# A change to a kernel

A Trainium2 kernel in raw Bass. Each change is traced through the code before it is run; then its result is given, and at the end why.

## The inputs

From the reference program:

~~~python
kernel_name = 'mk_adaln_d1_jaxref_r4_5ee368'
~~~

The reference program's inputs, by name, type and shape:

~~~text
L0_attn_x: float32 [4, 512, 512]
L0_attn_wq: float32 [512, 3072]
L0_attn_wkv_a: float32 [512, 192]
L0_attn_wkv_b: float32 [128, 4096]
L0_attn_wo: float32 [2048, 512]
L0_ffn_wa: float32 [512, 16]
L0_ffn_rg: float32 [16, 512, 256]
L0_ffn_rgb: float32 [16, 256]
L0_ffn_rw1: float32 [16, 512, 256]
L0_ffn_rb1: float32 [16, 256]
L0_ffn_rw2: float32 [16, 256, 512]
L0_ffn_rb2: float32 [16, 512]
L0_ffn_sg: float32 [2, 512, 256]
L0_ffn_sgb: float32 [2, 256]
L0_ffn_sw1: float32 [2, 512, 256]
L0_ffn_sb1: float32 [2, 256]
L0_ffn_sw2: float32 [2, 256, 512]
L0_ffn_sb2: float32 [2, 512]
L0_c: float32 [4, 512]
L0_wmod: float32 [512, 3072]
~~~

## The kernel

This version passes the check below. Parts that the changes do not touch are left out, as marked.

~~~python
from contextlib import ExitStack
import numpy as np
import concourse.bass as bass
from concourse import mybir
ALU = mybir.AluOpType
ACT = mybir.ActivationFunctionType
AX = mybir.AxisListType
F32 = mybir.dt.float32
F32R = mybir.dt.float32r
BF16 = mybir.dt.bfloat16
I32 = mybir.dt.int32
U32 = mybir.dt.uint32
B, S, D = 4, 512, 512
H, NOPE, ROPE, VD, LORA = 16, 128, 64, 128, 128
E, SH, F = 16, 2, 256
P = 128
DC = D // P
FC = F // P
TB = S // P
# ... lines 20 to 30 left out
class Chain:
    def __init__(self, eng, sem, base=0):
        self.eng, self.sem, self.base, self.n = eng, sem, base, 0
# ... lines 34 to 36 left out
    def wait(self):
        self.n += 1
        self.eng.wait_ge(self.sem, self.base + self.n)
class Kernel:
    def __init__(self, nc, ctx, ins, out):
        self.nc, self.ctx, self.out = nc, ctx, out
# ... lines 43 to 46 left out
        self.wqk_d = d("wqk_d", [H, P, 2, DC, P], F32)
        self.hT_d = d("hT_d", [B, P, DC, 2, S], F32)
        self.cT_d = d("cT_d", [B, P, 2, S], F32)
        self.kpe_d = d("kpe_d", [B, P, 2, S], F32)
        self.c_d = d("c_d", [B, P, TB, 2, P], F32)
        self.qpe_d = d("qpe_d", [B, H * HALF // P, P, P // HALF, S], F32)
        self.mhl_d = d("mhl_d", [H // 2, P, 2, 2, D], F32)
# ... lines 54 to 57 left out
        self.h2_d = d("h2_d", [B * S, D], F32)
        self.h2T_d = d("h2T_d", [P, DC, 2, S], F32)
        self.y_d = d("y_d", [NBLK * PB, D], F32)
        self.ident = self.sb("ident", [P, P], F32)
    def sb(self, name, shape, dt, ctx=None):
        return (ctx or self.ctx).enter_context(self.nc.sbuf_tensor(name, shape, dt))
    def ps(self, name, shape, dt, ctx):
        return ctx.enter_context(self.nc.psum_tensor(name, shape, dt))
    def sem(self, name):
# ... lines 67 to 73 stand in the diff
def split3(nc, out, pairs):
    last = None
# ... lines 76 to 80 left out
class Front:
    def __init__(self, K, ctx):
        sb = lambda n, s, d: K.sb(n, s, d, ctx)
        self.x0 = sb("f_x0", [P, TB, D], F32)
        self.mask = sb("f_mask", [P, S], BF16)
# ... lines 86 to 96 left out
    def stats(self, nc, dve, b, x, seen):
# ... lines 98 to 103 left out
        dve.sem_inc(self.step_v, 1)
# ... lines 105 to 117 left out
class Batch:
# ... lines 119 to 122 left out
        self.cv = K.sb("a_cv", [P, TB, 2, P], F32R, ctx)
        self.wqk = K.sb("a_wqk", [P, 2, 2, DC, P], F32R, ctx)
# ... lines 125 to 131 left out
        self.K = K
    def load_w(self, sp, g, u):
        sp.dma_start(self.wqk[:, u].rearrange("p s c n -> p (s c n)").bitcast(F32),
                     self.K.wqk_d[bass.ds(g % H, 1)].rearrange("a p s c n -> p (a s c n)")).then_inc(self.w_in[u], 16)
# ... lines 136 to 147 left out
    def stored(self, eng):
        for u in range(2):
            eng.wait_ge(self.out_h[u], 16 * (B // 2 + 1 - u))
            eng.wait_ge(self.out_q[u], 16 * (B * TB // 2 + 1))
            eng.wait_ge(self.out_s[u], 32 * (H // 2))
        self.latents_stored(eng)
    def latents_stored(self, eng):
        eng.wait_ge(self.out_k, 16 * (P // HALF + 1) * B)
        eng.wait_ge(self.out_c, 16 * B)
# ... lines 157 to 170 left out
def stage_front(K, N, X, A, W, modcol):
    nc = K.nc
    NQ = H * ROPE
    NC = LORA + ROPE
    GH = P // HALF
    NG = H // GH
    KST = 16 * (GH + 1)
    FEW = B - 1
    assert NG == TB == DC == 4 and ROPE + ROPE == P and 1 + FEW * (NG + 1) == H
# ... lines 180 to 184 left out
    with ExitStack() as ctx:
        sb = lambda n, s, d: K.sb(n, s, d, ctx)
        wpe = sb("p_wpe", [P, DC, 2, NG, 2, P], F32R)
        wc = sb("p_wc", [P, DC, 2, 2 * P], F32R)
        hT = [sb("p_hT", [P, DC, 2, S], F32R), A.hT[:, 0]]
        ck_ = sb("p_ck", [P, 2, 2, S], F32R)
        cr_ = sb("p_cr", [P, TB, 2, P], F32R)
        qs = sb("p_qs", [P, 2, 4, S], F32R)
        mc = sb("p_mc", [P, 2, 2, DC], F32)
        xs = [X.x0, N.x]
        hf = N.acc[:, 0:2]
        cf = N.acc[:, 2]
        kr = N.acc[:, 3]
        qc = N.t[:, :, :].rearrange("p (a b) n -> p a b n", a=2)
        qr = N.h[:, :, :].rearrange("p (a b) n -> p a b n", a=2)
        tab = N.rows
        cs, csg = N.t[0:B, 0], N.t[0:B, 1]
        maskf = N.acc[:, 3, 0:P]
        ck = lambda b, n: A.cT[:, 0] if b == FEW and n == 0 else ck_[:, n]
# ... lines 204 to 211 stand in the diff
        w_in, wc_in, t_in, w_hi, w_lo = (K.sem("p_w_in"), K.sem("p_wc_in"), X.t_in, K.sem("p_w_hi"), K.sem("p_w_lo"))
        x_n, x_t, mc_ok = X.x_n, K.sem("p_x_t"), K.sem("p_mc_ok")
        h_hi, h_full, h_lo = K.sem("p_h_hi"), K.sem("p_h_full"), K.sem("p_h_lo")
# ... lines 215 to 232 left out
        def sync(sp, late):
# ... lines 234 to 253 left out
            def store_h(b):
                sp.wait_ge(h_hi, b * DC + DC)
# ... lines 256 to 273 left out
            sp.dma_start(K.ident[:, :], K.ins["c_const"][0]).then_inc(const_in, 16)
# ... lines 275 to 286 left out
            sp.dma_start(N.rows[:, :, :], K.ins["c_rope"].rearrange("a p n -> p a n")).then_inc(t_in, 16)
# ... lines 288 to 291 left out
            for b in range(FEW):
                if b + 2 < B:
                    sp.wait_ge(x_t, b * DC + DC)
# ... lines 295 to 311 left out
            for u in range(2):
                sp.wait_ge(out_s[u], 32 * (H // 2))
# ... lines 314 to 332 left out
        def gpsimd(pool):
# ... lines 334 to 344 left out
            nc.gpsimd.memset(X.mask[:, 0:S - P], 0.0).then_inc(mask_z, 1)
            pool.wait_ge(mask_in, 16)
            nc.gpsimd.tensor_copy(X.mask[:, S - P:S], maskf).then_inc(mask_z, 1)
            pool.wait_ge(const_in, 16)
            nc.gpsimd.tensor_copy(X.one[:, :], K.ident[:, :]).then_inc(mask_z, 1)
# ... lines 350 to 357 left out
        def scalar(act):
            def h_high(b, c):
                v = b % 2
                act.wait_ge(x_t, b * DC + c + 1)
                if c == 0:
                    act.wait_ge(mc_ok, b + 1)
                act.wait_ge(out_h[v], b // 2 * 16 + 16)
                nc.scalar.activation(hT[v][:, c, 0], px[:, c % 2], ACT.Identity, bias=mc[:, v, 0, c:c + 1],
                                     scale=mc[:, v, 1, c:c + 1]).then_inc(h_hi, 1)
            def q_high(b, g):
                act.wait_ge(rot, b * NG + g + 2)
                act.wait_ge(out_q[g % 2], (b * 2 + g // 2) * 16 + 16)
                nc.scalar.activation(qs[:, g % 2, 0::2], qr[:, g % 2], ACT.Copy).then_inc(q_hi, 1)
            def take(h):
                act.wait_ge(tr, h + 1)
                nc.scalar.activation(W.wqT[:, :], pw, ACT.Copy).then_inc(ev, 1)
                nc.scalar.activation(W.kvT[:, :], pm[:, 0:KVD], ACT.Copy).then_inc(ev, 1)
            def high(h):
# ... lines 376 to 379 left out
                nc.scalar.activation(W.hl[:, u, 0], pw, ACT.Copy).then_inc(s_hi, 1)
                nc.scalar.activation(W.ml[:, u, 0], pm, ACT.Copy).then_inc(s_hi, 1)
            def latents(b):
# ... lines 383 to 385 left out
                nc.scalar.activation(ck(b, 0)[:, 0], pc[:, 0], ACT.Copy).then_inc(c_hi, 1)
            def rope_key(b):
                act.wait_ge(k_rot, b + 1)
                nc.scalar.activation(ck(b, 1)[:, 0], kr, ACT.Copy).then_inc(k_hi, 1)
            def turned(b):
# ... lines 391 to 393 left out
                nc.scalar.activation(cr(b)[:, :, 0], pc[:, 0].rearrange("p (t n) -> p t n", t=TB), ACT.Copy).then_inc(r_hi, 1)
            for u in range(2):
                act.sem_inc(out_h[u], 16)
                act.sem_inc(out_q[u], 16)
            act.sem_inc(out_k, KST)
            act.sem_inc(out_c, 16)
# ... lines 400 to 402 left out
            nc.scalar.activation(wc[:, :, 0, 0:P], wcst[:, :, 0:LORA], ACT.Copy).then_inc(w_hi, 1)
            for e in range(2):
                part = wcst[:, :, LORA + e:NC:2]
                for i in range(2):
                    o = P + (e * 2 + i) * HALF
                    nc.scalar.activation(wc[:, :, 0, o:o + HALF], part, ACT.Copy).then_inc(w_hi, 1)
# ... lines 409 to 415 left out
            for c in range(DC):
                for e in range(2):
                    nc.scalar.activation(wpe[:, c, 0, :, e].rearrange("p g (h r) -> p g h r", r=HALF),
                                         wst[:, c, e::2].rearrange("p (g h r) -> p g h r", h=GH, r=HALF),
                                         ACT.Copy).then_inc(w_hi, 1)
# ... lines 421 to 440 left out
        def last_query(act):
            act.wait_ge(rot, B * NG + 1)
            act.wait_ge(out_q[1], B * NG // 2 * 16)
            nc.scalar.activation(qs[:, 1, 0::2], qr[:, 1], ACT.Copy).then_inc(q_hi, 1)
        def vector(dve):
# ... lines 446 to 453 left out
            def h_whole_low(b, c):
                v = b % 2
                dve.wait_ge(h_hi, b * DC + c + 1)
# ... lines 457 to 466 left out
            def mod_row(v):
# ... lines 468 to 477 left out
                dve.sem_inc(mod_ok, 1)
            def latents(b):
                dve.wait_ge(c_hi, b + 1)
                nc.vector.tensor_tensor(ck(b, 0)[:, 1], pc[:, 0], ck(b, 0)[:, 0].bitcast(F32), ALU.subtract).then_inc(c_lo, 1)
            def rope_key(b):
# ... lines 483 to 486 left out
                nc.vector.tensor_tensor(qc[0:ROPE, 1, 0], pc[ROPE:P, 1], tab[ROPE:P, 3], ALU.mult).then_inc(k_rd, 1)
# ... lines 488 to 503 left out
            dve.sem_inc(q_rd, 2)
            for credit in (r_lo, k_rd, rot):
                dve.sem_inc(credit, 1)
# ... lines 507 to 563 left out
        def tensor(pe):
            def x_trans(b, c):
                if b or c >= 2:
                    pe.wait_ge(h_full, b * DC + c - 1)
                for t in range(TB):
                    m = nc.tensor.transpose(px[:, c % 2, t * P:(t + 1) * P], xs[b % 2][:, t, c * P:(c + 1) * P], K.ident[:, :])
                m.then_inc(x_t, 1)
# ... lines 571 to 573 left out
            def latent(b, n):
# ... lines 575 to 578 left out
                product(pc[:, n], b, lambda c, s: wc[:, c, s, n * P:(n + 1) * P]).then_inc(cp, 1)
# ... lines 580 to 663 left out
            pe.wait_ge(s_lo, 2 * H)
# ... lines 665 to 672 left out
class SecondNorm:
    def __init__(self, K, ctx):
        self.K = K
        sb = lambda n, s, d: K.sb(n, s, d, ctx)
        self.acc = sb("n_acc", [P, TB, D], F32)
# ... lines 678 to 680 left out
        self.rows = sb("n_rows", [P, 4, D], F32)
# ... lines 682 to 703 left out
    def cleared(self):
        for i in range(TB):
            self.K.nc.gpsimd.memset(self.acc[:, i], 0.0).then_inc(self.acc_used, 1)
    def load(self, pool, b):
        K = self.K
# ... lines 709 to 711 left out
    def steps(self, pool, b):
        K, nc, tt = self.K, self.K.nc, self.K.nc.gpsimd.tensor_tensor
        ch = self.chain
        x, t, h = self.x, self.t, self.h
        def tiles(out, a, b_, op, sem):
            for i in range(TB):
                ins = tt(out[:, i:i + 1], a[:, i:i + 1], b_(i), op)
                if sem is ch.sem:
                    ins.then_inc(sem, 1)
                    ch.n += 1
            if sem is ch.sem:
# ... lines 723 to 725 left out
        row = lambda v: lambda i: self.rows[:, v:v + 1].broadcast_to([P, 1, D])
        tile_of = lambda src: lambda i: src[:, i:i + 1]
        tiles(t, self.acc, row(0), ALU.mult, ch.sem)
# ... lines 729 to 739 left out
        pool.dma_start(K.h2_d[b * S:(b + 1) * S].rearrange("(t p) n -> p t n", p=P), h[:, :, :]).then_inc(self.h2_out, 16)
        tiles(t, h, lambda i: self.b2[:, :].unsqueeze(1).broadcast_to([P, 1, D]), ALU.add, ch.sem)
        tiles(t, t, row(3), ALU.mult, ch.sem)
        tiles(x, x, tile_of(t), ALU.add, ch.sem)
# ... lines 744 to 750 stand in the diff
        dve.wait_ge(self.dch, TB)
        dve.sem_inc(freed, 1)
    def last_stats(self, i):
        self.K.nc.vector.bn_stats(self.st[:, i], self.x[:, i]).then_inc(self.dch, 1)
    def last_var(self, dve):
        dve.wait_ge(self.dch, 2 * TB)
        dve.sem_inc(self.step, 1)
# ... lines 758 to 769 left out
    def last_modulated(self, dve, h, v, op, n, done=None):
        for i in range(TB):
            dve.wait_ge(self.dch, n * TB + i + 1)
            ins = self.K.nc.vector.tensor_tensor(h[:, i], h[:, i], self.rows[:, v], op).then_inc(self.dch, 1)
        if done is not None:
            dve.wait_ge(self.dch, (n + 2) * TB)
            dve.sem_inc(done, 1)
# ... lines 777 to 785 left out
    def stats(self, dve, n):
        nc = self.K.nc
        dve.wait_ge(self.dch, n * (2 * TB) + TB)
        dve.sem_inc(self.step, 1)
# ... lines 790 to 793 left out
def stage_attention(K, N, X, A, front, rotated, mask_z):
    nc = K.nc
    front_sync, front_gpsimd, front_scalar, front_vector, front_tensor, last_query, last_rows = front
    PAIRS = H // 2
# ... lines 798 to 801 left out
    with ExitStack() as ctx:
        sb = lambda n, s, d: K.sb(n, s, d, ctx)
        hT, cT, kpe, cv = A.hT, A.cT, A.kpe, A.cv
        wqk, qpe, rw, w_in, q_in, raw_in = A.wqk, A.qpe, A.rw, A.w_in, A.q_in, A.raw_in
        qT = sb("a_qT", [P, 2, S], F32R)
# ... lines 807 to 813 left out
        oT = sb("a_oT", [P, 2, 2, S], F32R)
        stat = sb("a_stat", [P, 4, TB], F32)
        nmax, rsum, rinv = stat[:, 0], stat[:, 1], stat[:, 2]
# ... lines 817 to 825 stand in the diff
        b_in = [K.sem("a_b_in0"), K.sem("a_b_in1")]
        landed_h = K.sem("a_landed_h")
# ... lines 828 to 836 left out
        sp_hi, sp_lo = K.sem("a_sp_hi"), K.sem("a_sp_lo")
        step_d = K.sem("a_step_d")
# ... lines 839 to 844 stand in the diff
        groups = [(psT[:, 0], slice(0, 4 * P), [(0, 0)]),
                  (psT[:, 1], slice(OFF[3], OFF[3] + 4 * P), [(3, 0), (1, P)]),
                  (psX[:, 0:2 * P], slice(OFF[2], OFF[2] + 2 * P), [(2, 0)])]
        HALF_ = [(slice(0, 2 * P), [(0, 0, 2), (1, 0, 1)]), (slice(2 * P, S), [(0, 2, 2), (1, 1, 2), (2, 0, 2), (3, 0, 1)])]
# ... lines 849 to 855 stand in the diff
                for v in range(2):
                    pair(m * 2 + v, v, 4, False, phase, n)
            for i in range(4):
                pair(i, i % 2, i, False, 0, None)
            QB = PAIRS // 2
            if not norms:
                with eng.Fori(2, DBL[0]) as m:
# ... lines 863 to 869 stand in the diff
                    two(m, 0)
                two(QB, 0)
                two(QB + 1, 0, 0)
                with eng.Fori(QB + 2, 2 * QB) as m:
# ... lines 874 to 884 stand in the diff
        def chunks(g, u, phase):
            if phase == 1:
                return [(0, 2 * g - EARLY), (1, 2 * g - EARLY + 1)]
            return [(u, g + (EXTRA if phase else 0))]
        with nc.Block() as block:
            @block.sync
            def _(sp):
# ... lines 892 to 894 left out
                def load_m(n, v):
                    sp.dma_start(mh[:, v].rearrange("p u s n -> p (u s n)").bitcast(F32),
                                 K.mhl_d[bass.ds(n % PAIRS, 1)].rearrange("a p u s n -> (a p) (u s n)")).then_inc(mh_in[v], 16)
# ... lines 898 to 952 left out
                with sp.Fori(2, DBL[0] - 1) as m:
                    four(m, 4, 0)
# ... lines 955 to 961 stand in the diff
                             K.w1s_d[E].rearrange("p c s n -> p (c s n)")).then_inc(K.shared_in, 16)
                four(B * H // 4 - 1, 4, 2, True)
                for b in range(2):
                    sp.wait_ge(ws_out[b], 32 * ((B * H + EXTRA) // 2 + 1))
            @block.gpsimd
            def _(pool):
# ... lines 968 to 975 left out
                def load_c(b):
                    pool.dma_start(cv[:, :, :, :].rearrange("p t s n -> p (t s n)").bitcast(F32),
# ... lines 978 to 997 left out
                pool.sem_inc(landed_h, 1)
                pool.wait_ge(b_in[1], 32)
                pool.sem_inc(landed, 1)
                for b in range(1, B):
                    pool.wait_ge(pv, H * b)
                    load_c(b)
                    if b + 1 < B:
                        pool.wait_ge(qp, H * b)
                        pool.wait_ge(sc, 4 * H * b)
                        load(b + 1)
                    pool.wait_ge(c_in, 16 * b)
                    pool.sem_inc(landed_c, 1)
                    pool.wait_ge(ac, b * (PAIRS * TB) + TB)
# ... lines 1011 to 1013 left out
                    if b + 1 < B:
                        pool.wait_ge(h_in[(b + 1) % 2], 16 * (b // 2 + 1))
                        pool.sem_inc(landed_h, 1)
                        pool.wait_ge(b_in[(b + 1) % 2], 32 * (b // 2 + 1))
                        pool.sem_inc(landed, 1)
# ... lines 1019 to 1021 left out
                pool.dma_start(N.h[:, :, :], K.h2_d[0:S].rearrange("(t p) n -> p t n", p=P)).then_inc(K.rows_in, 16)
                pool.wait_ge(N.loaded, 16 * SH + 32 * B)
            @block.scalar
            def _(act):
                def first_low(g):
                    act.wait_ge(sc, g * 4 + 2)
                    nc.scalar.activation(pr[0], score_low, ACT.Copy).then_inc(lw, 1)
# ... lines 1029 to 1033 left out
                def shares(g):
                    act.wait_ge(rc, g + 1)
                    for i in range(TB):
                        nc.scalar.activation(pr[i], pr[i], ACT.Copy, scale=rinv[:, i:i + 1]).then_inc(nr, 1)
                def q_high(g):
                    act.wait_ge(qp, g + 1)
                    nc.scalar.activation(qT[:, 0], psX[:, :], ACT.Copy, scale=SCALE).then_inc(q_hi, 1)
                def o_high(n, half, bank=psY[:, :]):
                    act.wait_ge(pv, n * 2 + half + 1)
                    nc.scalar.activation(oT[:, :, 0, HALF_[half][0]], two_of(bank), ACT.Copy).then_inc(o_hi, 1)
                def p_high(g, u):
                    for k, (src, dst, _) in enumerate(groups):
                        act.wait_ge(pt, g * 3 + k + 1)
                        nc.scalar.activation(pT[:, u, 0, dst], src, ACT.Copy).then_inc(p_hi, 1)
                def split_high(b, i):
                    act.wait_ge(raw_in[b], (i // 2) * 48 + 48)
                    act.wait_ge(ws_out[b], (i // 2) * 32 + 32)
                    nc.scalar.activation(ws[:, b, 0], rw[:, b], ACT.Copy).then_inc(sp_hi, 1)
# ... lines 1052 to 1076 left out
                for b in range(2):
                    act.sem_inc(ws_out[b], 32)
                q_high(0)
                last_query(act)
                run(act, pair)
                for half in range(2):
                    o_high(B * PAIRS - 1, half, (psY if half == 0 else psX)[:, :])
            @block.vector
            def _(dve):
                dve.sem_inc(p_lo, 1)
                front_vector(dve)
                for landed_ in (landed_h, landed, landed_c):
                    dve.sem_inc(landed_, 1)
                dve.sem_inc(o_lo, 1)
                dve.sem_inc(ac, TB)
                dve.wait_ge(mask_z, 2)
                def softmax(g, between):
                    for i in range(TB):
# ... lines 1095 to 1097 left out
                        dve.sem_inc(step_d, 1)
                        w = (i + 1) * P
                        rest_of = mask[:, S - w:S] if i else pr[0]
# ... lines 1101 to 1112 left out
                def q_low(g):
                    dve.wait_ge(q_hi, g + 1)
                    nc.vector.scalar_tensor_tensor(out=qT[:, 1], in0=psX[:, :], scalar=SCALE, in1=qT[:, 0].bitcast(F32),
                                                   op0=ALU.mult, op1=ALU.subtract).then_inc(q_lo, 1)
                def o_low(n, half, bank=psY[:, :]):
# ... lines 1118 to 1128 left out
                def add_out(n, t, src=psZ[:, :]):
                    dve.wait_ge(ot, n * 4 + t + 2)
                    dve.wait_ge(N.acc_used, n // PAIRS * TB + t + 1)
                    dve.wait_ge(ac, n * 4 + t + 1)
                    nc.vector.tensor_tensor(acc[:, t], src, acc[:, t], ALU.add).then_inc(ac, 1)
                def pair(n, v, early, last, phase, norm):
                    for u in range(2):
# ... lines 1136 to 1154 left out
                        if first and not last:
                            add_out(n - 1, 3, psY[:, :])
# ... lines 1157 to 1159 left out
                        if norm is not None:
# ... lines 1161 to 1165 left out
                add_out(*rest[0], ends[0])
                for half in range(2):
                    o_low(B * PAIRS - 1, half, (psY if half == 0 else psX)[:, :])
                for i, (n, t) in enumerate(rest):
# ... lines 1170 to 1176 stand in the diff
            def _(pe):
                def qproj(g, u, transposed):
                    pe.wait_ge(landed_h, g // H + 1)
                    pe.wait_ge(w_in[u], (g // 2) * 16 + 16)
                    pe.wait_ge(p_lo, transposed * 3 + 1)
                    h_ = lambda c, s: hT[:, bass.ds((g // H) % 2, 1), c, s].rearrange("p a n -> p (a n)")
                    split3(nc, psX[:, :], [(wqk[:, u, 0, c], wqk[:, u, 1, c], h_(c, 0), h_(c, 1))
                                           for c in range(DC)]).then_inc(qp, 1)
                def scores(g, u):
                    pe.wait_ge(landed, g // H + 1)
                    pe.wait_ge(q_lo, g + 1)
                    pe.wait_ge(q_in[u], (g // 2) * 16 + 16)
                    both = lambda src: src[:, bass.ds((g // H) % 2, 1), :, 0:P].rearrange("p a s n -> p (a s) n")
# ... lines 1190 to 1192 left out
                    nc.tensor.matmul(score[0], qT[:, 1, 0:P], cT[:, bass.ds((g // H) % 2, 1), 0, 0:P].rearrange("p a n -> p (a n)"),
                                     start=False, stop=False)
                    nc.tensor.matmul(score[0], X.one[:, :], mask[:, S - P:S], start=False, stop=True).then_inc(sc, 1)
                    for i in range(1, TB):
# ... lines 1197 to 1199 left out
                        k_ = lambda src, s: src[:, bass.ds((g // H) % 2, 1), s, 0:w].rearrange("p a n -> p (a n)")
# ... lines 1201 to 1205 left out
                def values(n, half, bank=psY[:, :], ahead=0):
                    pe.wait_ge(landed_c, n // PAIRS + 1)
# ... lines 1208 to 1224 left out
                def transposes(g):
                    pe.wait_ge(nr, g * 4 + 4)
                    for k, (dst, _, parts) in enumerate(groups):
                        for j, o in parts:
                            for i in range(j, TB):
                                m = nc.tensor.transpose(dst[:, o + (i - j) * P:o + (i - j + 1) * P],
                                                        pr[i][:, j * P:(j + 1) * P], K.ident[:, :])
# ... lines 1232 to 1239 left out
                def pair(n, v, early, last, *_):
                    for u in range(2):
# ... lines 1242 to 1254 left out
                        if early:
                            if u:
                                output(n - 1, 1 - v, 2)
                                if not last:
                                    output(n - 1, 1 - v, 3, psY[:, :], 1)
                            else:
                                output(n - 1, 1 - v, 0)
                                values(n - 1, 1)
# ... lines 1263 to 1268 stand in the diff
                mod(0, range(DC // 2))
                pe.wait_ge(*rotated)
# ... lines 1271 to 1280 stand in the diff
    LAST = B - 1
    RS = 3
# ... lines 1283 to 1289 left out
    with ExitStack() as ctx:
        sb = lambda n, s, d, c=ctx: K.sb(n, s, d, c)
        w2 = sb("s_w2", [P, SH, FC, 2, D], F32R)
        ring1 = sb("s_ring1", [P, B, DC, 2, S], F32R)
        ring2 = sb("s_ring2", [P, RS, FC, 2, D], F32R)
        hT = ring1
        yT = ring2[:, 1:RS].rearrange("p r f s n -> p (r f) s n")
# ... lines 1297 to 1300 left out
        with ExitStack() as own:
            lt = sb("s_lt", [2 * E, S], F32, own)
# ... lines 1303 to 1314 left out
        two = sb("s_two", [2 * E, E], F32)
# ... lines 1316 to 1327 left out
        bt = N.acc
        h3 = N.h
        small = N.rows[:, 0, 0:NS]
        braw = N.rows[0:48, 1:3]
        xg = N.rows
# ... lines 1333 to 1352 left out
        before = small[:, E:E + E * E].rearrange("p (e f) -> p e f", f=E)
        blk, blk1 = (small[:, E + E * E:E + E * E + n] for n in (NBLK, NK))
        line = small[:, NS - P:NS]
        gb4 = N.h
        total = [N.rows, N.acc, N.t, N.x]
# ... lines 1358 to 1364 stand in the diff
        pr, pn = pl[:, NT * E:2 * NT * E], pl[:, 0:E]
        py = pl[:, 0:FC * PB]
        pgf = pg[:, :, :, :].rearrange("p a b n -> p (a b) n")
        final = {LAST: [po[:, 0], po[:, 1], px[:, :], pl[:, :]], 2: [pg[:, 0, 0], pg[:, 0, 1], pg[:, 1, 0], pg[:, 1, 1]]}
        sem = lambda n: K.sem("s_" + n)
        many = lambda n, c: [K.sem(f"s_{n}{i}") for i in range(c)]
# ... lines 1371 to 1376 stand in the diff
        gate, up, ge, y_ok, y_hi, y_lo = sem("gate"), sem("up"), sem("ge"), sem("y_ok"), sem("y_hi"), sem("y_lo")
        sh_o, so_ok, base_ok = sem("sh_o"), sem("so_ok"), sem("base_ok")
# ... lines 1379 to 1381 left out
        pre1_in, pre2_in, rw1_in, rw2_in = many("pre1_in", RS), many("pre2_in", RS), many("rw1_in", RS), many("rw2_in", RS)
        landed1, landed2 = sem("landed1"), sem("landed2")
# ... lines 1384 to 1393 left out
        spot = lambda c, b: po[:, 1] if b in (1, 2) and c % 2 else (px[:, :] if b else pgf[:, c])
        def blocks(eng, step):
            for u in range(XS):
                step(0, u)
            with eng.Fori(1, JL - 1) as j:
# ... lines 1399 to 1409 left out
        with nc.Block() as block:
            @block.sync
            def _(sp):
                def rows(b, s):
                    sp.dma_start(hx[:, s], K.h2_d[b * S:(b + 1) * S].rearrange("(t p) n -> p t n", p=P)).then_inc(hx_in[s], 16)
                def weights(dst1, dst2, e, s1, s2):
                    if dst1 is not None:
                        sp.dma_start(dst1.rearrange("p c s n -> p (c s n)").bitcast(F32),
                                     K.w1s_d[e].rearrange("p c s n -> p (c s n)")).then_inc(s1, 16)
                    if dst2 is not None:
# ... lines 1420 to 1429 left out
                sp.dma_start(bst[0:SH], K.ins["L0_ffn_sgb"]).then_inc(wa_in, 16)
                sp.dma_start(bst[SH:2 * SH], K.ins["L0_ffn_sb1"]).then_inc(wa_in, 16)
# ... lines 1432 to 1437 stand in the diff
                for e in range(SH):
                    weights(None, w2[:, e], E + e, None, sw2_in[e])
# ... lines 1440 to 1446 left out
                sp.dma_start(K.h2_d[LAST * S:B * S].rearrange("(t p) n -> p t n", p=P), h3[:, :, :]).then_inc(h3_out, 16)
# ... lines 1448 to 1464 left out
                sp.sem_inc(landed1, 1)
                sp.wait_ge(pre2_in[0], 16)
                sp.sem_inc(landed2, 1)
# ... lines 1468 to 1470 left out
                for e in (1, 2):
                    sp.wait_ge(pre1_in[e], 16)
                    sp.sem_inc(landed1, 1)
                    sp.wait_ge(pre2_in[e], 16)
                    sp.sem_inc(landed2, 1)
# ... lines 1476 to 1499 stand in the diff
                             K.h2T_d.rearrange("p c s n -> p (c s n)")).then_inc(late_in, 16)
# ... lines 1501 to 1515 left out
            def _(pool):
# ... lines 1517 to 1520 left out
                pool.wait_ge(x_t, LAST * DC)
# ... lines 1522 to 1557 left out
            def _(act):
                def h_high(b, c):
                    act.wait_ge(x_t, turn(c, b) + 1)
                    nc.scalar.activation(hT[:, b, c, 0], spot(c, b), ACT.Copy).then_inc(h_hi, 1)
                def logits(b):
                    act.wait_ge(lg, b + 1)
                    src = px if b == LAST else po[:, 0]
                    nc.scalar.activation(lt[:, :], src[0:2 * E, :], ACT.Copy).then_inc(lt_ok, 1)
                def gelu(b, m):
# ... lines 1567 to 1572 left out
                    nc.scalar.activation(ys[:, m % 2], pg[:, m % 2, 0], ACT.Gelu, bias=bT[:, m % FC, m // FC:m // FC + 1]).then_inc(ge, 1)
                def y_high(b, m):
                    act.wait_ge(y_ok, place_of[b] * NU + m + 1)
                    nc.scalar.activation(yT[:, m, 0], ys[:, m % 2], ACT.Copy).then_inc(y_hi, 1)
                def affinity():
                    act.wait_ge(lg_t, B)
                    nc.scalar.activation(af, pl[:, 0:NT * E].rearrange("p (t e) -> p t e", e=E), ACT.Sigmoid).then_inc(sig, 1)
                for c in range(DC):
                    h_high(0, c)
                act.wait_ge(wa_in, 48)
                act.wait_ge(wa_zero, 1)
                nc.scalar.activation(wa[:, :, 0:E], waf[:, :, :], ACT.Copy).then_inc(wa_hi, 1)
                for m in range(2):
                    h_high(1 + m, 0)
                    h_high(1 + m, 1)
# ... lines 1588 to 1591 left out
                    h_high(1 + m, 2)
                    h_high(1 + m, 3)
                gelu(0, 2)
                logits(0)
                h_high(LAST, 0)
                y_high(0, 2)
                logits(1)
                h_high(LAST, 1)
                gelu(0, 3)
                logits(2)
                h_high(LAST, 2)
                h_high(LAST, 3)
# ... lines 1604 to 1609 left out
                def one_hot(k, u):
                    nc.scalar.activation(oh[:, u], sel[:, bass.ds(k, 1)].broadcast_to([P, P]), ACT.Copy).then_inc(oh_ok, 1)
                def x_high(k, u):
                    act.wait_ge(tr, k + 1)
                    nc.scalar.activation(xT[:, u % 2, 0], px[:, :].rearrange("p (c n) -> p c n", c=DC), ACT.Copy).then_inc(x_hi, 1)
# ... lines 1615 to 1617 left out
                nc.scalar.activation(eT[32:32 + E].rearrange("p u s f n -> p (u s f n)"), braw[32:32 + E].rearrange("p a n -> p (a n)"),
                                     ACT.Copy).then_inc(bs_hi, 1)
# ... lines 1620 to 1623 left out
                def step(j, u):
# ... lines 1625 to 1634 left out
                    nc.scalar.activation(y2[:, u % 2], pg[:, u % 2, 0, 0:F], ACT.Gelu).then_inc(eg, 1)
# ... lines 1636 to 1638 left out
                    nc.scalar.activation(eT[:, u % 2, 0], py.rearrange("p (f n) -> p f n", f=FC), ACT.Copy).then_inc(e_hi, 1)
                blocks(act, step)
                def scaled(i):
# ... lines 1642 to 1645 left out
                    nc.scalar.activation(at[:, i % NA], got[i % NG][:, i % (NG // 2) * TOP], ACT.Copy, scale=wt[:, 0, t:t + 1]).then_inc(a_ok, 1)
# ... lines 1647 to 1660 left out
            def _(dve):
# ... lines 1662 to 1665 left out
                def h_low(b, c):
                    dve.wait_ge(h_hi, turn(c, b) + 1)
# ... lines 1668 to 1704 left out
                def ranked():
# ... lines 1706 to 1713 left out
                    dve.sem_inc(rk_ok, 1)
# ... lines 1715 to 1735 left out
                def tables():
# ... lines 1737 to 1741 left out
                    ch.after(v.tensor_reduce(bef[:, 1], cmp[:, :, RS - 1::RS], AX.X, ALU.add))
                    ch.after(v.tensor_scalar(bef[:, 0], bef[:, 0], float(E - 1), None, ALU.min))
                    ch.after(v.tensor_scalar(be1[:, :], bef[:, 0], 1.0, None, ALU.add))
                    ch.after(v.scalar_tensor_tensor(out=slot[:, :], in0=bef[:, 1], scalar=-float(RS), in1=bef[:, 0],
# ... lines 1746 to 1752 left out
                    dve.sem_inc(tab_ok, 1)
# ... lines 1754 to 1759 left out
                tt_(two[:, :], K.ident[0:2 * E, 0:E], K.ident[0:2 * E, E:2 * E], ALU.add)
                for c in range(DC):
# ... lines 1762 to 1767 stand in the diff
                dve.wait_ge(bias_ok, 1)
                h_low(1, 0)
# ... lines 1770 to 1777 left out
                dve.wait_ge(x_t, DC)
# ... lines 1779 to 1821 left out
                def rows(k, j, u):
# ... lines 1823 to 1834 left out
                def step(j, u):
# ... lines 1836 to 1839 left out
                    tt_(y2[:, u % 2], pg[:, u % 2, 0, F:2 * F], y2[:, u % 2], ALU.mult).then_inc(em, 1)
# ... lines 1841 to 1849 left out
                    if isinstance(j, int) and j == JL - 1:
# ... lines 1851 to 1854 left out
                        if u == TB - 1:
                            dve.sem_inc(base3, 1)
# ... lines 1857 to 1922 left out
            def _(pe):
                def x_trans(b, c):
                    n = turn(c, b)
                    if n >= 6:
                        pe.wait_ge(h_lo, n if b == LAST and c else n - 1)
                    src = N.h if b in (0, LAST) else hx[:, b % 2]
                    for t in range(TB):
                        m = nc.tensor.transpose(spot(c, b)[:, t * P:(t + 1) * P], src[:, t, c * P:(c + 1) * P], K.ident[:, :])
                    m.then_inc(x_t, 1)
# ... lines 1932 to 2010 left out
                def order():
# ... lines 2012 to 2018 left out
                    r.then_inc(ranks, 1)
# ... lines 2020 to 2028 stand in the diff
                        pe.wait_ge(wa_in, 48)
                        for f in range(FC):
                            t = nc.tensor.transpose(po[:, 0, f * 2 * SH:(f + 1) * 2 * SH], bst[:, f * P:(f + 1) * P],
                                                    K.ident[0:2 * SH, 0:2 * SH])
                        t.then_inc(bias_t, 1)
                    pe.wait_ge(hx_in[1 - m], 16)
                    x_trans(1 + m, 0)
                    x_trans(1 + m, 1)
                    first_(0, m, 1, up)
                    x_trans(1 + m, 2)
                    x_trans(1 + m, 3)
# ... lines 2040 to 2045 left out
                x_trans(LAST, 0)
                by_token(0)
                router(1)
                x_trans(LAST, 1)
# ... lines 2050 to 2052 left out
                x_trans(LAST, 2)
                first_(0, 3, 1, up)
                x_trans(LAST, 3)
# ... lines 2056 to 2090 left out
                def expert(k):
                    return pe.value_load(be1[0:1, bass.ds(k, 1)], min_val=1, max_val=E)
                def place(k):
                    return pe.value_load(slot[0:1, bass.ds(k, 1)], min_val=0, max_val=RS - 1)
                def gated(k, u, e, s):
                    ahead = None
                    pe.wait_ge(landed1, e)
# ... lines 2098 to 2108 left out
                    nc.tensor.matmul(pg[:, u % 2, 0], oh[:, u], bs[:, 0], start=False, stop=True).then_inc(fo, 1)
                    return ahead
                def out(k, u, e, s):
                    pe.wait_ge(landed2, e)
# ... lines 2113 to 2144 left out
                pe.sem_inc(step_e, 1)
                now, old = (expert(0), place(0)), None
# ... lines 2147 to 2164 left out
def program(nc, ins, out):
    with ExitStack() as ctx:
        K = Kernel(nc, ctx, ins, out)
        K_N = ExitStack()
        with K_N:
            N = SecondNorm(K, K_N)
# ... lines 2171 to 2176 stand in the diff
                A = Batch(K, att, hT)
                X = Front(K, att)
# ... lines 2179 to 2184 left out
def constants():
    inv = (np.float32(1.0) / np.float32(10000.0) ** (np.arange(HALF, dtype=np.float32) * np.float32(2.0)
                                                     / np.float32(ROPE))).astype(np.float32)
    ang = (np.arange(S, dtype=np.float32)[:, None] * inv[None, :]).astype(np.float32)
# ... lines 2189 to 2197 left out
def kernel(**inputs):
# ... lines 2199 to 2206 left out
    out = nc.dram_tensor("out_0", (B, S, D), F32, kind="ExternalOutput").ap()
# ... lines 2208 to 2210 left out
~~~

## The check

Each version is built for the chip and then run in the instruction-level simulator with its race detector on. The run must end, and the outputs must be finite and agree with the reference within bounds. A version can fail by a data race, a semaphore race, a deadlock, NaN or inf, wrong values, a read of memory that it has not written, or a refusal by the build. The simulator fills memory that was never written with NaN and refuses most reads of bytes that still belong to an earlier tile. The race detector takes semaphore waits and drains, with what follows from them, as order. Queue order serves between TensorE's matmuls and transposes, except in the row-tile case below; on another engine it does not order a compute instruction's write after an earlier compute instruction's read, whatever the distance. It also counts as data races, when nothing orders them, two engines on one PSUM bank and 32-partition quadrant, reads included; two matmuls from different row tiles of one tiling mode into one bank and quadrant; and two Pool instructions in which different Q7 cores both read or both write the same 16 partitions, the cores being counted from each operand's start partition. A wait on an engine's compute instruction covers its earlier compute instructions. Most reads of SBUF or PSUM bytes last written under another tensor's name are refused, padding included.

## Change 1, to the kernel above

~~~diff
--- before.py
+++ after.py
@@ -67,7 +67,6 @@
         self.sems.append(self.nc.alloc_semaphore(name=name))
         return self.sems[-1]
     def free_sems(self):
-        self.nc.all_engine_barrier()
         self.nc.clear_and_free_semaphores(self.sems)
         self.nc.all_engine_barrier()
         self.sems = []
@@ -204,8 +203,7 @@
         cr = lambda b: cr_ if b < FEW else A.cv
         wcst = N.h[:, :, :].rearrange("p a n -> p (a n)")[:, 0:DC * NC].rearrange("p (c n) -> p c n", c=DC)
         wst = qs[:, :, :, :].bitcast(F32).rearrange("p a b n -> p (a b n)").rearrange("p (c n) -> p c n", c=DC)
-        px = K.ps("p_px", [P, 2, S], F32, ctx)
-        pc = K.ps("p_pc", [P, 2, S], F32, ctx)
+        px, pc = K.banks[:, 0], K.banks[:, 1]
         pq = K.ps("p_pq", [P, 2, 2, S], F32, ctx)
         pw, pm = pq[:, 1, 0], pq[:, 1, 1]
         pr = pc[0:B, 1]
@@ -744,7 +742,7 @@
     def last_share(self, dve, i):
         if i == 0:
             dve.wait_ge(self.loaded, 16 * SH + 32 * B)
-        self.K.nc.vector.tensor_tensor(self.acc[:, i], self.acc[:, i], self.rows[:, 0], ALU.mult)
+        return self.K.nc.vector.tensor_tensor(self.acc[:, i], self.acc[:, i], self.rows[:, 0], ALU.mult)
     def last_sums(self, dve, freed):
         for i in range(TB):
             self.K.nc.vector.tensor_tensor(self.x[:, i], self.acc[:, i], self.x[:, i], ALU.add).then_inc(self.dch, 1)
@@ -817,9 +815,7 @@
         msgn = wm[0:B, 0, 0]
         acc = N.acc
         mask = X.mask
-        psX = K.ps("a_psX", [P, 512], F32, ctx)
-        psY = K.ps("a_psY", [P, 512], F32, ctx)
-        psT = K.ps("a_psT", [P, 2, 512], F32, ctx)
+        psX, psY, psT = K.banks[:, 0, 0], K.banks[:, 0, 1], K.banks[:, 1]
         psS = K.ps("a_psS", [P, 3, 512], F32, ctx)
         psZ = K.ps("a_psZ", [P, 512], F32, ctx)
         h_in = [K.sem("a_h_in0"), K.sem("a_h_in1")]
@@ -839,6 +835,8 @@
         wm_in, mod_mm, mod_ev = [K.sem("a_wm_in0"), K.sem("a_wm_in1")], K.sem("a_mod_mm"), K.sem("a_mod_ev")
         mod_ch, mod_out = K.sem("a_mod_ch"), K.sem("a_mod_out")
         spare_bank = [psY[0:B, :], psZ[0:B, :]]
+        first_t = K.sem("a_first_t")
+        turned_bank = K.banks.rearrange("p a b n -> p (a b) n")
         N.sems("a_")
         score = [psS[:, 0, 0:P], psS[:, 0, 2 * P:4 * P], psS[:, 1, 0:3 * P], psS[:, 2, :]]
         score_low = psS[:, 0, P:2 * P]
@@ -849,7 +847,7 @@
         ends = [psS[:, 2], psZ[:, :]]
         rest = [(B * PAIRS - 2, 3)] + [(B * PAIRS - 1, t) for t in range(TB)]
         two_of = lambda bank: bank.rearrange("p (u n) -> p u n", u=2)
-        DBL = (10, 12)
+        DBL = (12, 14)
         EARLY = DBL[0] * 4
         def run(eng, pair, norms=False):
             def two(m, phase, n=None):
@@ -863,7 +861,7 @@
                     two(m, 0)
                 for m in range(*DBL):
                     two(m, 1)
-                with eng.Fori(DBL[1], B * QB - 1) as m:
+                for m in range(DBL[1], B * QB - 1):
                     two(m, 2)
             else:
                 with eng.Fori(2, QB) as m:
@@ -874,11 +872,12 @@
                     two(m, 0)
                 two(2 * QB, 0)
                 two(2 * QB + 1, 0, 1)
-                for m in range(*DBL):
-                    two(m, 1)
-                two(3 * QB, 2)
-                two(3 * QB + 1, 2, 2)
-                with eng.Fori(3 * QB + 2, B * QB - 1) as m:
+                with eng.Fori(2 * QB + 2, DBL[0]) as m:
+                    two(m, 0)
+                assert DBL == (3 * QB, 3 * QB + 2)
+                two(DBL[0], 1)
+                two(DBL[0] + 1, 1, 2)
+                for m in range(DBL[1], B * QB - 1):
                     two(m, 2)
             pair(B * PAIRS - 2, 0, 4, False, 2, None)
             pair(B * PAIRS - 1, 1, 4, True, 2, None)
@@ -955,7 +954,7 @@
                 four(DBL[0] - 1, 4, 0)
                 for m in range(*DBL):
                     four(m, 4, 1)
-                with sp.Fori(DBL[1], B * H // 4 - 1) as m:
+                for m in range(DBL[1], B * H // 4 - 1):
                     four(m, 4, 2)
                 sp.wait_ge(ws_out[1], 32 * (EARLY // 2 + EXTRA + 1))
                 sp.dma_start(hT[:, 0].rearrange("p c s n -> p (c s n)").bitcast(F32),
@@ -1170,7 +1169,7 @@
                     if i == 0:
                         continue
                     add_out(n, t, ends[i % 2])
-                    if n == B * PAIRS - 1:
+                    if n == B * PAIRS - 1 and t < TB - 1:
                         dve.wait_ge(ac, n * 4 + t + 1 + TB)
                         N.last_share(dve, t)
             @block.tensor
@@ -1263,6 +1262,10 @@
                         if not (last and u):
                             pe.wait_ge(q_lo, g + 2)
                         transposes(g)
+                def first_turned(c):
+                    for t in range(TB):
+                        m = nc.tensor.transpose(turned_bank[:, c, t * P:(t + 1) * P], N.h[:, t, c * P:(c + 1) * P], K.ident[:, :])
+                    m.then_inc(first_t, 1)
                 front_tensor(pe)
                 pe.sem_inc(ot, 1)
                 qproj(0, 0, 0)
@@ -1271,10 +1274,16 @@
                 pe.wait_ge(mask_z, 3)
                 run(pe, pair)
                 for i, (n, t) in enumerate(rest):
+                    if i == len(rest) - 1:
+                        pe.wait_ge(K.rows_in, 16)
+                        first_turned(0)
+                        first_turned(1)
                     output(n, n % 2, t, ends[i % 2], 1)
                     if i == 0:
                         values(B * PAIRS - 1, 0, ahead=1)
                         values(B * PAIRS - 1, 1, psX[:, :], 1)
+                first_turned(2)
+                first_turned(3)
 def stage_ffn(K, N, w1):
     nc = K.nc
     NU = SH * FC
@@ -1358,7 +1367,7 @@
         turns = [*range(TB, 2 * TB), *range(TB), *range(LAST * TB, NT), *range(2 * TB, LAST * TB)]
         AHEAD = 2
         place_of = {0: 0, 1: 1, LAST: 2, 2: 3}
-        pg = K.ps("s_pg", [P, 2, 2, S], F32, ctx)
+        pg = K.banks
         po = K.ps("s_po", [P, 2, D], F32, ctx)
         px = K.ps("s_px", [P, S], F32, ctx)
         pl = K.ps("s_pl", [P, S], F32, ctx)
@@ -1371,6 +1380,7 @@
         hx_in, sw1_in, sw2_in, wa_in = many("hx_in", 2), [K.shared_in, sem("sw1_in1")], many("sw2_in", SH), sem("wa_in")
         gb_in, bt_in, bt_out, c_in, br_in = sem("gb_in"), sem("bt_in"), sem("bt_out"), sem("c_in"), sem("br_in")
         h3_ok, acc_free, base3 = sem("h3_ok"), sem("acc_free"), sem("base3")
+        share_ok = sem("share_ok")
         bias_t, bias_ok, wa_hi, wa_ok = sem("bias_t"), sem("bias_ok"), sem("wa_hi"), sem("wa_ok")
         x_t, h_hi, h_lo = sem("x_t"), sem("h_hi"), sem("h_lo")
         lg, lt_ok, lg_t, wa_zero = sem("lg"), sem("lt_ok"), sem("lg_t"), sem("wa_zero")
@@ -1432,6 +1442,7 @@
                 rows(1, 1)
                 rows(2, 0)
                 weights(w1[:, 1], None, E + 1, sw1_in[1], None)
+                sp.wait_ge(share_ok, 1)
                 sp.dma_start(small, K.ins["c_small"].broadcast_to([P, NS])).then_inc(c_in, 16)
                 sp.dma_start(row[:, 0:1], K.ins["c_row"]).then_inc(c_in, 16)
                 sp.dma_start(trif, K.ins["c_const"][2]).then_inc(c_in, 16)
@@ -1476,24 +1487,28 @@
                 sp.wait_ge(so_ok, 2 * TB)
                 gbs(LAST)
                 sp.wait_ge(tab_ok, 1)
-                def expert(e, i, s):
+                def announce(s, n):
+                    sp.wait_ge(rw1_in[s], n * 16)
+                    sp.sem_inc(landed1, 1)
+                    sp.wait_ge(rw2_in[s], n * 16)
+                    sp.sem_inc(landed2, 1)
+                def expert(e, s, landing=None):
                     done = sp.value_load(lead[0:1, bass.ds(e - 2, 1)], min_val=1, max_val=NBLK)
                     sp.wait_ge(fo, done)
                     sp.sem_inc(step_p, 1)
                     sp.dma_start(ring1[:, s].rearrange("p c s n -> p (c s n)").bitcast(F32),
                                  K.w1s_d[bass.ds(e, 1)].rearrange("a p c s n -> (a p) (c s n)")).then_inc(rw1_in[s], 16)
+                    if landing is not None:
+                        announce(*landing)
                     sp.wait_ge(oo, done)
                     sp.dma_start(ring2[:, s].rearrange("p f s n -> p (f s n)").bitcast(F32),
                                  K.w2s_d[bass.ds(e, 1)].rearrange("a p f s n -> (a p) (f s n)")).then_inc(rw2_in[s], 16)
-                    sp.wait_ge(rw1_in[s], i * 16)
-                    sp.sem_inc(landed1, 1)
-                    sp.wait_ge(rw2_in[s], i * 16)
-                    sp.sem_inc(landed2, 1)
+                assert E % RS == 1
+                expert(RS, 0)
                 with sp.Fori(1, E // RS) as i:
-                    for s in range(RS):
-                        expert(i * RS + s, i, s)
-                for e in range(E // RS * RS, E):
-                    expert(e, e // RS, e % RS)
+                    for s in range(1, RS + 1):
+                        expert(i * RS + s, s % RS, (s - 1, i))
+                announce(0, E // RS)
                 sp.wait_ge(oo, sp.value_load(lead[0:1, E - 2:E - 1], min_val=1, max_val=NBLK))
                 sp.sem_inc(step_p, 1)
                 sp.dma_start(late.rearrange("p c s n -> p (c s n)").bitcast(F32),
@@ -1762,6 +1777,8 @@
                     h_low(0, c)
                 dve.wait_ge(wa_hi, 1)
                 tt_(wa[:, :, E:2 * E], waf[:, :, :], wa[:, :, 0:E].bitcast(F32), ALU.subtract).then_inc(wa_ok, 1)
+                N.last_share(dve, TB - 1).then_inc(share_ok, 1)
+                dve.wait_ge(share_ok, 1)
                 N.last_sums(dve, acc_free)
                 dve.wait_ge(bias_t, 1)
                 v.tensor_copy(bT[:, :, :], po[:, 0, 0:FC * 2 * SH].rearrange("p (f a) -> p f a", f=FC)).then_inc(bias_ok, 1)
@@ -2020,9 +2037,7 @@
                     for t in range(NT):
                         r = nc.tensor.matmul(pn, ones[:, :], mb[:, t], start=t == 0, stop=t == NT - 1)
                     r.then_inc(ranks, 1)
-                pe.wait_ge(K.rows_in, 16)
-                for c in range(DC):
-                    x_trans(0, c)
+                pe.sem_inc(x_t, DC)
                 for m in range(2):
                     first_(0, m, 0, gate)
                     if m == 0:
@@ -2171,6 +2186,7 @@
             with ExitStack() as own:
                 W = Weights(K, own)
             hT = K.sb("a_hT", [P, 2, DC, 2, S], F32R, K_N)
+            K.banks = K.ps("x_banks", [P, 2, 2, S], F32, K_N)[:, :, :, :]
             K.rows_in, K.shared_in = nc.alloc_semaphore(name="x_rows_in"), nc.alloc_semaphore(name="x_shared_in")
             modcol = N.b2[:, 0:B * 2 * DC].rearrange("p (b v c) -> p b v c", b=B, v=2)
             with ExitStack() as att:
~~~

### Trace

1. The hunks, in order.
- `free_sems`: the barrier before `clear_and_free_semaphores(self.sems)` is removed; the one after it stays.
- Front: `px`, `pc` become `K.banks[:, 0]`, `K.banks[:, 1]`.
- `last_share` returns its instruction.
- Attention: `psX`, `psY`, `psT` become parts of `K.banks`.
- New semaphore `first_t`, new view `turned_bank` of four banks.
- `DBL` goes from (10, 12) to (12, 14), so `EARLY` goes from 40 to 48.
- `run` without norms: the last `Fori` becomes a Python loop.
- `run` with norms: phases are rearranged around m = 10..14.
- SP: the last `Fori` becomes a Python loop.
- DVE tail: `last_share` is skipped for t = 3.
- PE: `first_turned(c)` transposes `N.h` into `turned_bank[:, c]`; c = 0, 1 come before the last `output`, c = 2, 3 after it.
- FFN: `pg = K.banks`, new `share_ok`, SP waits on it before writing `small`.
- SP expert loop: the announcement is deferred by one expert.
- FFN DVE: `last_share(TB - 1)` increments `share_ok` and waits on it.
- FFN PE: `x_trans(0, c)` is replaced by `pe.sem_inc(x_t, DC)`.
- `program`: `x_banks` is allocated.

2. PSUM space. Front: 4 + `pq` 4 = 8. Attention: 4 + 3 + 1 = 8. FFN: 4 + 2 + 1 + 1 = 8. The attention block calls the front's closures while `psS` and `psZ` are allocated, so these take the banks of `pq`, as before the change with the same layout if allocation order fixes addresses. The total fits the 8 banks.

3. The removed barrier. Is the clear still ordered after every wait and increment of the stage? In the old code a barrier stood on each side of the clear. Now the clear is the first thing emitted in `free_sems`. The call sites (lines 2179 to 2184) are left out, and what ends `with nc.Block() as block` is not printed. If the block's exit joins and drains all engines, the clear is ordered after the engines' work. If it does not, the clear can precede waits such as `sp.wait_ge(ws_out[b], ...)`. The Trainium skill does not say what the exit does. This question stays open on the printed lines.

4. `first_t`. PE increments it four times, to 4. No printed line waits on it. It is allocated with `K.sem`, so it is among the semaphores cleared. `first_turned(2)` and `first_turned(3)` are now the last PE instructions of the stage, and their completion is awaited by no engine in the stage. Before the change the last PE instruction was `output`, which `dve.wait_ge(ot, n * 4 + t + 2)` consumed: n = 31, t = 3 gives 129. The increments of `first_t` are therefore ordered with the clear only by whatever ends the block.

5. Reading the turned banks in the FFN. `pe.sem_inc(x_t, DC)` sets `x_t` to 4 at the start of the stage, and ACT `h_high(0, c)` reads `spot(c, 0)` = `pgf[:, c]`, the bank c of `x_banks`, written under that name by `first_turned(c)`. The Trainium skill, in "PSUM — Partial Sum Buffer", states that an increment made by the sequencer is no completion signal for earlier matmuls. The order can come from the remaining `all_engine_barrier()`, which lies between the stages and which already guarded every other cross-stage buffer. The count matches: four `x_trans(0, c)` gave 4 as well. The name matches, so no stale-tile read arises.

6. `first_turned(0)` and `(1)` overwrite `psX` and `psY`. Who read them last? `values(31, 0)` writes `psY` and `values(31, 1, psX)` writes `psX` at i = 0. ACT `o_high(31, half)` and DVE `o_low(31, half)` read them. The transposes come at i = 4, after `output(31, 1, 0..2)`. The body of `output` (lines 1232 to 1239) is left out. On the printed lines: DVE runs both `o_low` before `add_out(31, 0)`. `output` at i = 3 writes `ends[1]` = `psZ`, which `add_out(31, 0, ends[1])` read at i = 1, so the passing code needs PE to have waited on `ac` for that instruction before i = 3. A wait on a DVE instruction covers its earlier ones, so both `o_low` are covered. ACT's `o_high` feeds the `oT` columns that `output` reads for t up to 2, which spans both halves. The overwrite is ordered.

7. `first_turned(2)` and `(3)` overwrite `psT`. Its last readers are `p_high(63)` and the low part on DVE; `values(31, 1)` consumes those `pT` parts, so PE has waited on both. The source `N.h` is loaded by Pool with `K.rows_in`, and `pe.wait_ge(K.rows_in, 16)` stands before the first read. Could it deadlock? Pool's load follows its loop, whose last wait on `ac` is `ac >= 3 * 32 + 4` = 100, reached in batch 3 well before the tail. No cycle appears in the printed lines.

8. The double-chunk phase. `chunks` in phase 1 gives 2g − 48 and 2g − 47 for g = 48..55: chunks 48..63. The old run was g = 40..47, chunks 40..55, so eight extra either way, and `EXTRA` = 8 keeps phase 2 at g + 8 = 64..71. The norms branch covers m = 10, 11 in `Fori`, 12 and 13 in phase 1 with norm 2 at m = 13 as before, then m = 14. SP waits `ws_out[1] >= 32 * (24 + 8 + 1)` = 1056: credit 32 plus 32 odd chunks 1..63 of 32 each gives 1056, reachable after g = 55. The counts agree.

9. `share_ok`. `small` is `N.rows[:, 0, 0:NS]`, and `last_share(3)` reads `rows[:, 0]`; `sp.wait_ge(share_ok, 1)` closes that write-after-read. `dve.wait_ge(share_ok, 1)` orders `last_sums` after the write of `acc[:, 3]`. The DVE path to it needs `wa_hi`, hence `wa_in` = 48; the two printed `bst` loads precede the SP wait, and the third source is left out. With i = 3 `loaded` is not awaited, so the cleared semaphore is not touched.

10. The expert ring. Sequence: `expert(3, 0)`; i = 1: experts 4, 5, 6 in slots 1, 2, 0, announcing (0, 1), (1, 1), (2, 1); i = 4: experts 13, 14, 15 announcing (0, 4), (1, 4), (2, 4); then `announce(0, 5)`. Slot 0 receives 3, 6, 9, 12, 15, five loads, 80. Each wait on `rw1_in[s]` happens before the next load into slot s is issued, so each has one value. Deadlock? Expert e − 1 is announced after `fo >= lead[e − 2]`. The old code waited on `lead[e − 2]` before loading slot e % 3, which frees expert e − 3, so that count needs only experts up to e − 3. `oo >= done` needs expert e − 2 announced as well, since PE issues `out` for a block only after `gated` for the next. Those were announced earlier, so the ring advances.

11. Weighing. Steps 2 and 5 to 10 close on printed lines and counts. The open item is the clear without its leading barrier, which would show as a semaphore race on `first_t` or a tail wait, and it rests on what the block's exit does rather than on any printed fault. The riskiest new access is `first_turned(0)` over `psX`, closed by the `ac` order behind `output` at i = 3, with the FFN read closed by the remaining `all_engine_barrier()`. The forecast is a pass, with a semaphore race at the clear as the main alternative.

Verdict before the run: it passes the check (chance of passing: 60 in 100).

### Result

The version passed the check. It also gave the right result on a Trainium2 chip.

## Why change 1 passed

A near version read memory that it had not written, or went out of bounds:

~~~text
RuntimeError: Attempt to read data for psum tensor s_pg (id: 9) accessed memory that's potentially conflicting with
  - a_psT (line 65, 
~~~

From that version to this one (the hunks that bear on the fault; 2 others are left out):

~~~diff
--- before.py
+++ after.py
@@ -817,7 +816,5 @@
         acc = N.acc
         mask = X.mask
-        psX = K.ps("a_psX", [P, 512], F32, ctx)
-        psY = K.ps("a_psY", [P, 512], F32, ctx)
-        psT = K.ps("a_psT", [P, 2, 512], F32, ctx)
+        psX, psY, psT = K.banks[:, 0, 0], K.banks[:, 0, 1], K.banks[:, 1]
         psS = K.ps("a_psS", [P, 3, 512], F32, ctx)
         psZ = K.ps("a_psZ", [P, 512], F32, ctx)
@@ -839,7 +836,6 @@
         mod_ch, mod_out = K.sem("a_mod_ch"), K.sem("a_mod_out")
         spare_bank = [psY[0:B, :], psZ[0:B, :]]
-        first_t, first_hi = K.sem("a_first_t"), K.sem("a_first_hi")
-        turned_bank = [psX[:, :], psY[:, :], psT[:, 0], psT[:, 1]]
-        turned_high = [cv[:, 0:2].rearrange("p t s n -> p (t s n)"), wqk[:, 0, 0].rearrange("p c n -> p (c n)")]
+        first_t = K.sem("a_first_t")
+        turned_bank = K.banks.rearrange("p a b n -> p (a b) n")
         N.sems("a_")
         score = [psS[:, 0, 0:P], psS[:, 0, 2 * P:4 * P], psS[:, 1, 0:3 * P], psS[:, 2, :]]
@@ -1272,5 +1265,5 @@
                 def first_turned(c):
                     for t in range(TB):
-                        m = nc.tensor.transpose(turned_bank[c][:, t * P:(t + 1) * P], N.h[:, t, c * P:(c + 1) * P], K.ident[:, :])
+                        m = nc.tensor.transpose(turned_bank[:, c, t * P:(t + 1) * P], N.h[:, t, c * P:(c + 1) * P], K.ident[:, :])
                     m.then_inc(first_t, 1)
                 front_tensor(pe)
@@ -1375,5 +1368,5 @@
         AHEAD = 2
         place_of = {0: 0, 1: 1, LAST: 2, 2: 3}
-        pg = K.ps("s_pg", [P, 2, 2, S], F32, ctx)
+        pg = K.banks
         po = K.ps("s_po", [P, 2, D], F32, ctx)
         px = K.ps("s_px", [P, S], F32, ctx)
@@ -1600,7 +1593,6 @@
                     act.wait_ge(lg_t, B)
                     nc.scalar.activation(af, pl[:, 0:NT * E].rearrange("p (t e) -> p t e", e=E), ACT.Sigmoid).then_inc(sig, 1)
-                act.sem_inc(h_hi, 2)
-                h_high(0, 2)
-                h_high(0, 3)
+                for c in range(DC):
+                    h_high(0, c)
                 act.wait_ge(wa_in, 48)
                 act.wait_ge(wa_zero, 1)
@@ -2195,4 +2187,5 @@
                 W = Weights(K, own)
             hT = K.sb("a_hT", [P, 2, DC, 2, S], F32R, K_N)
+            K.banks = K.ps("x_banks", [P, 2, 2, S], F32, K_N)[:, :, :, :]
             K.rows_in, K.shared_in = nc.alloc_semaphore(name="x_rows_in"), nc.alloc_semaphore(name="x_shared_in")
             modcol = N.b2[:, 0:B * 2 * DC].rearrange("p (b v c) -> p b v c", b=B, v=2)
~~~

The change carries data in PSUM across a stage boundary. `first_turned(c)` transposes `N.h` into four banks at the end of attention, and ACT's `h_high(0, c)` reads them in the FFN as `spot(c, 0)` = `pgf[:, c]`. The deciding rule comes from the check's description and the message: most reads of SBUF or PSUM bytes last written under another tensor's name are refused.

The near version broke it. There `turned_bank = [psX[:, :], psY[:, :], psT[:, 0], psT[:, 1]]` wrote chunks 2 and 3 under `a_psT`, while the FFN allocated `pg = K.ps("s_pg", ...)` and read them with `h_high(0, 2)` and `h_high(0, 3)`. The message names that pair of tensors, `s_pg` against `a_psT`; the instruction is likely `h_high(0, 2)`. In the passing version `K.banks = K.ps("x_banks", ...)` lives in `K_N` across both stages, and `turned_bank`, `psT` and `pg = K.banks` are views of it, so writer and reader share one name. In the kernel before the change, `s_pg` was safe because `x_trans(0, c)` wrote it inside the FFN first.

`pe.sem_inc(x_t, DC)` gives no completion order; the Trainium skill, "PSUM — Partial Sum Buffer", says a sequencer increment can fire with matmuls in flight. The order likely comes from the remaining `all_engine_barrier()` or the block's exit. The near version on a chip: not run.

The trace in hindsight. Step 5 decided it: the banks are written and read under `x_banks`, so "no stale-tile read arises". Two sentences said too much. Step 5 has the barrier guard "every other cross-stage buffer", but the load of `K.w1s_d[E]` into `hT[:, 0]` crosses the stages on its own semaphore, `K.shared_in`, and before the change the load of `N.h` crossed them on `K.rows_in`. Step 11 says that steps 2 and 5 to 10 "close on printed lines and counts", although several of them rest on left-out lines, as listed below. The pass settles steps 3 and 4 for the checker: the clear raised no semaphore race with `first_t` or a tail wait, though it does not show whether the block's exit or the clear itself supplies that order. Steps 3, 4 and the ordering half of 5 rested on unprinted builder behaviour. Steps 6 and 7 inferred waits inside the left-out `output` and `values`. Step 8 inferred `EXTRA` = 8, step 9 left the third `wa_in` source open, and step 10 inferred what `lead` holds; the pass agrees with each.

To carry over. When a change leaves data in PSUM in one stage for a later stage to read, check that the writer and the reader are views of one tensor allocated in a context spanning both stages, not two names that land on the same banks. Check also what orders the read once the wait is met by a bare `sem_inc`.
